# A change to a kernel

A Trainium2 kernel in raw Bass for eight cores. Each change is traced through the code before it is run; then its result is given, and at the end why.

## The inputs

From the reference program:

~~~python
kernel_name = 'mk_recurrent_d1_jaxref_1024_5ef590'
def setup_inputs(seed: int = 0):
    np.random.seed(seed)
    _w = jnp.asarray
    def _L0_attn_setup():
        import jax, jax.numpy as jnp
        import numpy as np
        B, L, D = (32, 2048, 1024)
        key = jax.random.key(seed)
        ks = jax.random.split(key, 6)
        x = jax.random.normal(ks[0], (B, L, D), dtype=jnp.float32)
        lam0 = jax.random.uniform(ks[1], (D,), minval=0.7, maxval=0.9, dtype=jnp.float32)
        lambda_log = jnp.log(lam0)
        gamma = jnp.ones((D,), dtype=jnp.float32)
        scale = 1.0 / np.sqrt(D)
        W_in = jax.random.normal(ks[2], (D, D), dtype=jnp.float32) * scale
        b_in = jnp.zeros((D,), dtype=jnp.float32)
        W_out = jax.random.normal(ks[3], (D, D), dtype=jnp.float32) * scale
        b_out = jnp.zeros((D,), dtype=jnp.float32)
        return {'x': x, 'lambda_log': lambda_log, 'gamma': gamma, 'W_in': W_in, 'b_in': b_in, 'W_out': W_out, 'b_out': b_out}
    _L0_attn_in = _L0_attn_setup()
    def _L0_ffn_setup():
        import jax, jax.numpy as jnp
        import numpy as np
        DIM = 1024
        HIDDEN = 3072
        SCALE = 1.0 / 127.0
        def _dequant(w_int, dtype):
            return w_int.astype(dtype) * jnp.asarray(SCALE, dtype)
        key = jax.random.key(seed)
        k_x, k_g, k_u, k_d = jax.random.split(key, 4)
        x = jax.random.normal(k_x, (4, 2048, DIM), dtype=jnp.float32)
        w_gate = jax.random.randint(k_g, (HIDDEN, DIM), -127, 128, dtype=jnp.int32)
        w_up = jax.random.randint(k_u, (HIDDEN, DIM), -127, 128, dtype=jnp.int32)
        w_down = jax.random.randint(k_d, (DIM, HIDDEN), -127, 128, dtype=jnp.int32)
        return {'x': x, 'w_gate': w_gate, 'w_up': w_up, 'w_down': w_down}
    _L0_ffn_in = _L0_ffn_setup()
    _d = {
        "L0_attn_x": _L0_attn_in["x"],
        "L0_attn_lambda_log": _L0_attn_in["lambda_log"],
        "L0_attn_gamma": _L0_attn_in["gamma"],
        "L0_attn_W_in": _L0_attn_in["W_in"],
        "L0_attn_b_in": _L0_attn_in["b_in"],
        "L0_attn_W_out": _L0_attn_in["W_out"],
        "L0_attn_b_out": _L0_attn_in["b_out"],
        "L0_ffn_w_gate": _L0_ffn_in["w_gate"],
        "L0_ffn_w_up": _L0_ffn_in["w_up"],
        "L0_ffn_w_down": _L0_ffn_in["w_down"],
    }
    _x0 = _d["L0_attn_x"]
    _d["L0_attn_x"] = jax.random.normal(jax.random.fold_in(jax.random.key(seed), 1), (2, 16384, 1024), dtype=_x0.dtype)
    del _x0
    return _d
~~~

## The kernel

This version passes the check below. Lines that stand in the diff are not repeated here, as marked.

~~~python
import contextlib
import numpy as np
import ml_dtypes
import concourse.bass as bass
# ... lines 5 to 10 stand in the diff
D = 1024
H = 3072
T = 512
NT = 8
NK = D // 128
NHC = H // 128
# ... lines 17 to 49 stand in the diff
    s_sb = sb("s_sb", [128, 4 * D], BF16)
# ... lines 51 to 485 stand in the diff
        def _(eng):
            tensor_prog(eng)
        @block.vector
        def _(eng):
            vector_prog(eng)
        @block.scalar
        def _(eng):
            scalar_prog(eng)
        @block.sync
        def _(eng):
            sync_prog(eng)
        @block.gpsimd
        def _(eng):
            gpsimd_prog(eng)
    ctx.close()
    return nc
def make_in_maps(inputs):
    x = np.ascontiguousarray(np.asarray(inputs["L0_attn_x"], dtype=np.float32))
    lam_log = np.asarray(inputs["L0_attn_lambda_log"], dtype=np.float32)
    gamma = np.asarray(inputs["L0_attn_gamma"], dtype=np.float32)
    w_in = np.asarray(inputs["L0_attn_W_in"], dtype=np.float32)
    b_in = np.asarray(inputs["L0_attn_b_in"], dtype=np.float32)
    w_out = np.asarray(inputs["L0_attn_W_out"], dtype=np.float32)
    b_out = np.asarray(inputs["L0_attn_b_out"], dtype=np.float32)
# ... lines 510 to 530 stand in the diff
    for core in range(8):
        b, q = core // 4, core % 4
        own = x[b, q * 4096:(q + 1) * 4096, :]
        if q > 0:
            warm = x[b, q * 4096 - WARM: q * 4096, :]
            mask = np.ones((128, 1), dtype=np.float32)
        else:
            warm = x[b, 0:WARM, :]
            mask = np.zeros((128, 1), dtype=np.float32)
        m = dict(shared)
        m["xe"] = np.ascontiguousarray(np.concatenate([warm, own], axis=0))
        m["mask"] = mask
        in_maps.append(m)
    return in_maps
def kernel(**inputs):
    nc = build_nc()
    in_maps = make_in_maps(inputs)
    res = run_bass_kernel_spmd(nc, in_maps, core_ids=list(range(8)))
    out = np.empty((2, 16384, D), dtype=np.float32)
    for core in range(8):
        b, q = core // 4, core % 4
        out[b, q * 4096:(q + 1) * 4096, :] = res.results[core]["out"]
    return out
~~~

## The check

Each version is built for the chip and then run in the instruction-level simulator with its race detector on. The run must end, and the outputs must be finite and agree with the reference within bounds. A version can fail by a data race, a semaphore race, a deadlock, NaN or inf, wrong values, a read of memory that it has not written, or a refusal by the build. The simulator fills memory that was never written with NaN and refuses most reads of bytes that still belong to an earlier tile. The race detector takes semaphore waits and drains, with what follows from them, as order. Queue order serves between TensorE's matmuls and transposes, except in the row-tile case below; on another engine it does not order a compute instruction's write after an earlier compute instruction's read, whatever the distance. It also counts as data races, when nothing orders them, two engines on one PSUM bank and 32-partition quadrant, reads included; two matmuls from different row tiles of one tiling mode into one bank and quadrant; and two Pool instructions in which different Q7 cores both read or both write the same 16 partitions, the cores being counted from each operand's start partition. A wait on an engine's compute instruction covers its earlier compute instructions. Most reads of SBUF or PSUM bytes last written under another tensor's name are refused, padding included.

## Change 1, to the kernel above

~~~diff
--- before.py
+++ after.py
@@ -5,6 +5,7 @@
 import concourse.mybir as mybir
 from concourse.bass_utils import run_bass_kernel_spmd
 F32 = mybir.dt.float32
+F16 = mybir.dt.float16
 BF16 = mybir.dt.bfloat16
 AF = mybir.ActivationFunctionType
 ALU = mybir.AluOpType
@@ -17,33 +18,36 @@
 NGU = H // 256
 WARM = 256
 QINV = 1.0 / 127.0
-NSETUP_A = 16 * 3
-NSETUP_S = 16 * 5
+NRING = 3
+NSETUP = 16 * 7
+BORD = (2, 3, 0, 1, 4, 5, 6, 7)
+C_WTR = 12
+C_WIN = 16
 def build_nc():
     nc = bass.Bass("TRN2", target_bir_lowering=False)
     di = lambda name, sh, dt=F32: nc.dram_tensor(name, sh, dt, kind="ExternalInput").ap()
     xe = di("xe", [NT * T + WARM, D])
-    win_t = di("win_t", [D, D])
-    wout_t = di("wout_t", [D, D])
-    wgu_t = di("wgu_t", [D, 2 * H], BF16)
-    wd_t = di("wd_t", [H, D], BF16)
+    win_t = di("win_t", [128, NK * D])
+    wout_t = di("wout_t", [128, NK * D])
+    wgu_t = di("wgu_t", [NGU * 128, NK * 512], F16)
+    wd_t = di("wd_t", [128, NHC * D], BF16)
     ll_h = di("ll", [128, NK])
     gam_h = di("gam", [128, NK])
     bin_h = di("bin", [128, NK])
     bout_h = di("bout", [1, D])
     mask_h = di("mask", [128, 1])
-    ident_h = di("ident", [128, 128])
-    ones_h = di("ones1", [1, 128], BF16)
+    ident_h = di("ident", [128, 128], F16)
+    eps_h = di("epsv", [128, 1])
     out_h = nc.dram_tensor("out", [NT * T, D], F32, kind="ExternalOutput").ap()
     ctx = contextlib.ExitStack()
     sb = lambda name, sh, dt: ctx.enter_context(nc.sbuf_tensor(name, sh, dt))
     winT = sb("winT", [128, NK * D], BF16)
     woutT = sb("woutT", [128, NK * D], BF16)
-    wgubuf = [sb(f"wgubuf{i}", [128, NK * 512], BF16) for i in range(2)]
+    wgubuf = [sb(f"wgubuf{i}", [128, NK * 512], F16) for i in range(NRING)]
     wdfull = sb("wdfull", [128, NHC * D], BF16)
     xbuf = [sb(f"xbuf{i}", [128, 4 * D], F32) for i in range(2)]
-    xnb = sb("xnb", [128, 4 * D], F32)
-    xnbT = sb("xnbT", [128, NK * T], BF16)
+    xnb = sb("xnb", [128, 4 * D], F16)
+    xnbT = sb("xnbT", [128, NK * T], F16)
     guT = sb("guT", [128, NK * T], BF16)
     hTb = guT
     carry = sb("carry", [128, NK], F32)
@@ -51,435 +55,484 @@
     hbT = sb("hbT", [128, NHC * T], BF16)
     siluT = [sb(f"siluT{i}", [128, T], BF16) for i in range(2)]
     gslab = [sb(f"gslab{i}", [128, T], BF16) for i in range(4)]
+    boutb = sb("boutb", [128, D], F32)
     stats = sb("stats", [128, 48], F32)
-    mv = sb("mv", [128, 8], F32)
-    sq4 = sb("sq4", [128, 4], F32)
-    rstd4 = sb("rstd4", [128, 4], F32)
-    negmr4 = sb("negmr4", [128, 4], F32)
+    statw = sb("statw", [128, 24], F32)
+    mv = sb("mv", [128, 12], F32)
+    sq6 = sb("sq6", [128, 6], F32)
+    rstd6 = sb("rstd6", [128, 6], F32)
+    negmr6 = sb("negmr6", [128, 6], F32)
     lam_sb = sb("lam_sb", [128, NK], F32)
     ll_sb = sb("ll_sb", [128, NK], F32)
     gam_sb = sb("gam_sb", [128, NK], F32)
     bin_sb = sb("bin_sb", [128, NK], F32)
     bgam_sb = sb("bgam_sb", [128, NK], F32)
-    bout_sb = sb("bout_sb", [1, D], F32)
-    bout_bf = sb("bout_bf", [1, D], BF16)
     mask_sb = sb("mask_sb", [128, 1], F32)
-    ident_sb = sb("ident_sb", [128, 128], F32)
-    ones_sb = sb("ones_sb", [1, 128], BF16)
-    eps_h = di_eps = nc.dram_tensor("epsv", [128, 1], F32,
-                                    kind="ExternalInput").ap()
+    ident_sb = sb("ident_sb", [128, 128], F16)
     eps_sb = sb("eps_sb", [128, 1], F32)
     dummy_sb = sb("dummy_sb", [128, 1], F32)
+    xw = xbuf[0]
+    xnw = xbuf[0][:, 2 * D:3 * D].bitcast(F16)
+    xnwT = s_sb[:, 0:NK * WARM].bitcast(F16)
+    guw = s_sb[:, NK * WARM:2 * NK * WARM]
     pb = [ctx.enter_context(nc.psum_tensor(f"pb{i}", [128, 512], F32))
           for i in range(8)]
+    pbh = [p[:, :].bitcast(F16) for p in pb]
     sem = lambda name: ctx.enter_context(nc.semaphore(name))
-    s_xw0, s_xw1, s_x1 = sem("s_xw0"), sem("s_xw1"), sem("s_x1")
+    s_x1 = [sem(f"s_x1_{j}") for j in range(4)]
+    s_xw = sem("s_xw")
     s_x = [sem("s_x_even"), sem("s_x_odd")]
-    s_seta, s_sets = sem("s_seta"), sem("s_sets")
+    s_set, s_bout = sem("s_set"), sem("s_bout")
     s_win, s_wout, s_wd = sem("s_win"), sem("s_wout"), sem("s_wd")
-    s_wgu = [sem("s_wgu0"), sem("s_wgu1")]
+    s_wgu = [sem(f"s_wgu{i}") for i in range(NRING)]
     s_out = [sem("s_out_even"), sem("s_out_odd")]
+    s_fin = sem("s_fin")
     s_tr, s_u, s_gate, s_up = sem("s_tr"), sem("s_u"), sem("s_gate"), sem("s_up")
     s_s, s_down = sem("s_s"), sem("s_down")
-    s_sqrt, s_ln, s_bout = sem("s_sqrt"), sem("s_ln"), sem("s_bout")
-    s_lam = sem("s_lam")
+    s_aggr, s_sqrt, s_rstd, s_ln = sem("s_aggr"), sem("s_sqrt"), sem("s_rstd"), sem("s_ln")
+    s_lam, s_bgam, s_r = sem("s_lam"), sem("s_bgam"), sem("s_r")
     s_tev_a, s_tev_v = sem("s_tev_a"), sem("s_tev_v")
     s_gu, s_gsilu, s_dsilu = sem("s_gu"), sem("s_gsilu"), sem("s_dsilu")
-    s_aggr, s_rstd, s_bgam = sem("s_aggr"), sem("s_rstd"), sem("s_bgam")
     s_scan, s_carry, s_h, s_sev = sem("s_scan"), sem("s_carry"), sem("s_h"), sem("s_sev")
-    s_comb_v, s_comb_p = sem("s_comb_v"), sem("s_comb_p")
-    DORD = (1, 0, 2, 3)
-    BORD = (2, 3, 0, 1, 4, 5, 6, 7)
-    n_tr = lambda k, kc: 8 * k + kc + 1
+    s_comb, s_comb_v = sem("s_comb"), sem("s_comb_v")
+    n_tr = lambda k, q: q + 1 if k == 1 else 5 + q if k == 0 else 4 * k - 1 + q
+    n_tev = lambda k, i: i + 1 if k == 1 else 3 if k == 0 else 2 * k + i
+    n_ln = lambda k, j: j + 1 if k == 1 else 5 + j if k == 0 else 4 * k - 1 + j
+    n_stat = lambda k, j: j + 1 if k == 1 else 5 if k == 0 else 4 + k
     n_u = lambda k, ec: 8 * k + ec + 1
     n_c = lambda k, c: NHC * (k - 1) + c + 1
     n_s = lambda k, b: 8 * (k - 1) + b + 1
-    n_down = lambda k, m: 4 * (k - 1) + DORD.index(m) + 1
-    n_ln = lambda k: 2 + 4 * k
-    n_tev = lambda k, kc: 4 * k + kc // 2 + 1
-    n_dsilu = lambda k, b: 8 * (k - 1) + BORD.index(b) + 1
-    s_tev = lambda kc: s_tev_v if kc % 2 else s_tev_a
+    n_r = lambda k, m: 4 * (k - 1) + m + 1
+    n_b = lambda k, b: 8 * (k - 1) + BORD.index(b) + 1
+    n_carry = lambda k: k + 1
     def width(k):
         return WARM if k == 0 else T
-    def blocks(k):
-        return 2 if k == 0 else 4
     def wait_x(eng, k):
         if k == 0:
-            eng.wait_ge(s_xw1, 16)
-        elif k == 1:
-            eng.wait_ge(s_x1, 16)
-        else:
+            eng.wait_ge(s_xw, 16)
+        elif k >= 2:
             eng.wait_ge(s_x[k % 2], 16 * (k // 2))
-    def wait_tev(eng, k, kc):
-        eng.wait_ge(s_tev(kc), n_tev(k, kc))
-    def wait_comb(eng, k, b):
-        eng.wait_ge(s_comb_p, 8 * (k - 1) + BORD.index(b) + 1)
     def x_src(k):
         r0 = WARM + (k - 1) * T
         return xe[r0:r0 + T, :].rearrange("(j p) c -> p j c", p=128)
     def x_dst(k):
         return xbuf[k % 2][:, :].rearrange("p (j c) -> p j c", c=D)
     def tensor_prog(eng):
-        eng.wait_ge(s_seta, NSETUP_A)
-        eng.wait_ge(s_sets, NSETUP_S)
-        for k in range(NT + 1):
+        def transpose_first():
+            for j in range(4):
+                eng.wait_ge(s_ln, n_ln(1, j))
+                for kc in range(NK):
+                    ins = eng.transpose(
+                        pbh[kc // 2][:, (kc % 2) * T + j * 128:(kc % 2) * T + (j + 1) * 128],
+                        xnb[:, j * D + kc * 128:j * D + (kc + 1) * 128],
+                        ident_sb[:, :])
+                    if j == 3 and kc % 2 == 1:
+                        ins.then_inc(s_tr, 1)
+        def transpose_warm():
+            eng.wait_ge(s_ln, n_ln(0, 1))
+            for kc in range(NK):
+                for j in range(2):
+                    ins = eng.transpose(
+                        pbh[kc // 4][:, (kc % 4) * WARM + j * 128:(kc % 4) * WARM + (j + 1) * 128],
+                        xnw[:, j * D + kc * 128:j * D + (kc + 1) * 128],
+                        ident_sb[:, :])
+                if kc % 4 == 3:
+                    ins.then_inc(s_tr, 1)
+        def transpose(k):
+            eng.wait_ge(s_ln, n_ln(k, 3))
+            for kc in range(NK):
+                if kc == 0:
+                    eng.wait_ge(s_dsilu, n_b(k - 1, 1))
+                    eng.wait_ge(s_up, n_c(k - 1, NHC - 1))
+                for j in range(4):
+                    ins = eng.transpose(
+                        pbh[kc // 2][:, (kc % 2) * T + j * 128:(kc % 2) * T + (j + 1) * 128],
+                        xnb[:, j * D + kc * 128:j * D + (kc + 1) * 128],
+                        ident_sb[:, :])
+                if kc % 2 == 1:
+                    ins.then_inc(s_tr, 1)
+        def project_in(k):
             tw = width(k)
-            jw = blocks(k)
-            eng.wait_ge(s_ln, n_ln(k))
-            if k == 1:
-                eng.wait_ge(s_gu, n_u(0, 7))
-            for kc in range(NK):
-                if kc >= 4:
-                    wait_tev(eng, k, kc - 4)
-                elif k >= 2:
-                    eng.wait_ge(s_dsilu, n_dsilu(k - 1, kc))
-                for j in range(jw):
-                    ins = eng.transpose(
-                        pb[kc % 4][:, j * 128:(j + 1) * 128],
-                        xnb[:, j * D + kc * 128: j * D + kc * 128 + 128],
-                        ident_sb[:, :])
-                ins.then_inc(s_tr, 1)
             if k == 0:
                 eng.wait_ge(s_win, 16)
             for ec in range(NK):
-                if ec == 0:
-                    wait_tev(eng, k, 4)
-                elif ec == 1:
-                    wait_tev(eng, k, 5)
-                else:
+                if ec >= 2:
                     eng.wait_ge(s_gu, n_u(k, ec - 2))
+                elif k == 1:
+                    eng.wait_ge(s_gu, n_u(0, 6 + ec))
                 for kc in range(NK):
-                    if ec == 0:
-                        wait_tev(eng, k, kc)
+                    if ec == 0 and k == 0 and kc % 4 == 0:
+                        eng.wait_ge(s_tev_v if kc else s_tev_a, n_tev(0, 0))
+                    if ec == 0 and k >= 2 and kc % 2 == 0:
+                        eng.wait_ge(s_tev_v if kc % 4 else s_tev_a, n_tev(k, kc // 4))
+                    rhs = (xnwT[:, kc * WARM:(kc + 1) * WARM] if k == 0
+                           else xnbT[:, kc * T:(kc + 1) * T])
                     ins = eng.matmul(
                         pb[ec % 2][:, 0:tw],
-                        winT[:, kc * D + ec * 128: kc * D + ec * 128 + 128],
-                        xnbT[:, kc * T: kc * T + tw],
-                        start=(kc == 0), stop=(kc == NK - 1))
+                        winT[:, kc * D + ec * 128:kc * D + ec * 128 + 128],
+                        rhs, start=(kc == 0), stop=(kc == NK - 1))
                 ins.then_inc(s_u, 1)
-            if k == 0:
-                continue
-            for g in range(NGU):
-                G = (k - 1) * NGU + g
-                eng.wait_ge(s_wgu[G % 2], 16 * (G // 2 + 1))
-                for cc in range(2):
-                    c = 2 * g + cc
-                    gb = 2 + 2 * (c % 2)
-                    ub = 3 + 2 * (c % 2)
-                    if c >= 2:
-                        eng.wait_ge(s_gsilu, n_c(k, c - 2))
-                        eng.wait_ge(s_h, n_c(k, c - 2))
-                    elif k >= 2:
-                        eng.wait_ge(s_dsilu, n_dsilu(k - 1, 3 if c == 0 else 5))
-                    for kc in range(NK):
-                        ins = eng.matmul(
-                            pb[gb][:, 0:512],
-                            wgubuf[G % 2][:, kc * 512 + cc * 128: kc * 512 + cc * 128 + 128],
-                            xnbT[:, kc * T:(kc + 1) * T],
-                            start=(kc == 0), stop=(kc == NK - 1))
-                    ins.then_inc(s_gate, 1)
-                    for kc in range(NK):
-                        ins = eng.matmul(
-                            pb[ub][:, 0:512],
-                            wgubuf[G % 2][:, kc * 512 + 256 + cc * 128: kc * 512 + 256 + cc * 128 + 128],
-                            xnbT[:, kc * T:(kc + 1) * T],
-                            start=(kc == 0), stop=(kc == NK - 1))
-                    ins.then_inc(s_up, 1)
+        def gate_up(k, c):
+            g, cc = c // 2, c % 2
+            G = (k - 1) * NGU + g
+            gb = 2 + 2 * cc
+            if cc == 0:
+                eng.wait_ge(s_wgu[G % NRING], 16 * (G // NRING + 1))
+            if c >= 2:
+                eng.wait_ge(s_gsilu, n_c(k, c - 2))
+            elif k >= 2:
+                eng.wait_ge(s_dsilu, n_b(k - 1, 3 if c == 0 else 5))
+            elif c == 0:
+                eng.wait_ge(s_tev_a, n_tev(1, 1))
+                eng.wait_ge(s_tev_v, n_tev(1, 1))
+            for kc in range(NK):
+                ins = eng.matmul(
+                    pb[gb][:, 0:512],
+                    wgubuf[G % NRING][:, kc * 512 + cc * 128:kc * 512 + cc * 128 + 128],
+                    xnbT[:, kc * T:(kc + 1) * T],
+                    start=(kc == 0), stop=(kc == NK - 1))
+            ins.then_inc(s_gate, 1)
+            if c >= 2:
+                eng.wait_ge(s_h, n_c(k, c - 2))
+            for kc in range(NK):
+                ins = eng.matmul(
+                    pb[gb + 1][:, 0:512],
+                    wgubuf[G % NRING][:, kc * 512 + 256 + cc * 128:kc * 512 + 256 + cc * 128 + 128],
+                    xnbT[:, kc * T:(kc + 1) * T],
+                    start=(kc == 0), stop=(kc == NK - 1))
+            ins.then_inc(s_up, 1)
+        def project_out(k):
             if k == 1:
                 eng.wait_ge(s_wout, 16)
-            eng.wait_ge(s_scan, n_u(k, 7))
-            eng.wait_ge(s_gu, n_u(k, NK - 1))
+            eng.wait_ge(s_gu, n_u(k, 7))
             for b in range(8):
                 m, n = b // 2, b % 2
                 if b >= 2:
                     eng.wait_ge(s_sev, n_s(k, b - 2))
-                eng.matmul(
-                    pb[b % 2][:, 0:512], ones_sb[0:1, :],
-                    bout_bf[0:1, n * 512:(n + 1) * 512],
-                    start=True, stop=False)
                 for kc in range(NK):
+                    if b == 0:
+                        eng.wait_ge(s_scan, n_u(k, kc))
                     ins = eng.matmul(
                         pb[b % 2][:, 0:512],
-                        hTb[:, kc * T + m * 128: kc * T + m * 128 + 128],
-                        woutT[:, kc * D + n * 512: kc * D + n * 512 + 512],
-                        start=False, stop=(kc == NK - 1))
+                        hTb[:, kc * T + m * 128:kc * T + m * 128 + 128],
+                        woutT[:, kc * D + n * 512:kc * D + n * 512 + 512],
+                        start=(kc == 0), stop=(kc == NK - 1))
                 ins.then_inc(s_s, 1)
-            eng.wait_ge(s_h, n_c(k, NHC - 1))
-            eng.wait_ge(s_gsilu, n_c(k, NHC - 1))
-            eng.wait_ge(s_wd, 64 * k)
-            for m in DORD:
-                if m == 0:
-                    eng.wait_ge(s_sev, n_s(k, 7))
-                if k >= 2:
-                    eng.wait_ge(s_dsilu, n_dsilu(k - 1, 2 * m + 1))
-                for c in range(NHC):
-                    for n in range(2):
-                        ins = eng.matmul(
-                            pb[2 * m + n][:, 0:512],
-                            hbT[:, c * T + m * 128: c * T + m * 128 + 128],
-                            wdfull[:, c * D + n * 512: c * D + n * 512 + 512],
-                            start=(c == 0), stop=(c == NHC - 1))
-                ins.then_inc(s_down, 1)
+        def down(k, b):
+            m, n = b // 2, b % 2
+            if k >= 2:
+                eng.wait_ge(s_dsilu, n_b(k - 1, b))
+            if b < 2:
+                eng.wait_ge(s_sev, n_s(k, 6 + b))
+            for c in range(NHC):
+                if k == 1 and c % 6 == 0 and b == BORD[0]:
+                    eng.wait_ge(s_wd, 16 * (c // 6 + 1))
+                if b == BORD[0] and c == 0:
+                    eng.wait_ge(s_h, n_c(k, NHC - 1))
+                ins = eng.matmul(
+                    pb[b][:, 0:512],
+                    hbT[:, c * T + m * 128:c * T + m * 128 + 128],
+                    wdfull[:, c * D + n * 512:c * D + n * 512 + 512],
+                    start=(c == 0), stop=(c == NHC - 1))
+            ins.then_inc(s_down, 1)
+        eng.wait_ge(s_set, NSETUP)
+        transpose_first()
+        for k in range(1, NT + 1):
+            if k >= 2:
+                project_in(k)
+            for c in range(NHC):
+                if k == 1 and c == C_WTR:
+                    transpose_warm()
+                if k == 1 and c == C_WIN:
+                    project_in(0)
+                    project_in(1)
+                gate_up(k, c)
+            project_out(k)
+            for b in BORD:
+                if b == 6 and k < NT:
+                    transpose(k + 1)
+                down(k, b)
     def scalar_prog(eng):
-        def sqrt(k):
-            if k == 0:
-                eng.wait_ge(s_seta, NSETUP_A)
-            eng.wait_ge(s_aggr, n_ln(k))
-            if k >= 1:
-                eng.wait_ge(s_rstd, k)
-            eng.drain()
-            nj = blocks(k)
-            eng.activation(sq4[:, 0:nj], mv[:, 1:2 * nj:2], AF.Sqrt,
+        def sqrt(k, j, w):
+            eng.wait_ge(s_aggr, n_stat(k, j))
+            if k >= 2:
+                eng.wait_ge(s_rstd, n_stat(k, j) - 1)
+            a = 4 if k == 0 else j
+            eng.activation(sq6[:, a:a + w], mv[:, 2 * a + 1:2 * (a + w):2], AF.Sqrt,
                            bias=eps_sb[:, 0:1]).then_inc(s_sqrt, 1)
-        def ln_apply(k):
-            p = k % 2
-            eng.wait_ge(s_rstd, k + 1)
-            wait_x(eng, k)
-            if k == 0:
-                eng.wait_ge(s_xw0, 16)
-            if k >= 2:
-                eng.wait_ge(s_sev, n_s(k - 1, 7))
-            elif k == 1:
-                eng.wait_ge(s_tr, n_tr(0, 7))
-            for j in range(blocks(k)):
-                eng.activation(
-                    xnb[:, j * D:(j + 1) * D], xbuf[p][:, j * D:(j + 1) * D],
-                    AF.Identity, bias=negmr4[:, j:j + 1],
-                    scale=rstd4[:, j:j + 1]).then_inc(s_ln, 1)
-            eng.activation(dummy_sb[:, :], eps_sb[:, :], AF.Silu)
-        def down_silu(k, bs):
-            for b in bs:
-                eng.wait_ge(s_down, n_down(k, b // 2))
-                if b >= 4:
-                    wait_comb(eng, k, b - 4)
-                    if k == NT and b % 2:
-                        eng.wait_ge(s_comb_v, (3, 1, 5, 7).index(b - 4) + 1)
-                elif k >= 2:
-                    wait_comb(eng, k - 1, 4 + b)
-                eng.activation(gslab[b % 4][:, :], pb[b][:, 0:512], AF.Silu,
-                               scale=QINV).then_inc(s_dsilu, 1)
-        sqrt(0)
-        ln_apply(0)
-        eng.wait_ge(s_seta, NSETUP_A)
-        eng.activation(lam_sb[:, :], ll_sb[:, :], AF.Exp).then_inc(s_lam, 1)
-        eng.wait_ge(s_sets, NSETUP_S)
-        eng.copy(bout_bf[:, :], bout_sb[:, :]).then_inc(s_bout, 1)
-        eng.drain()
-        for k in range(NT + 1):
+        def ln_apply(k, j):
+            eng.wait_ge(s_rstd, n_stat(k, j))
+            if k == 1:
+                eng.wait_ge(s_x1[j], 16)
+            else:
+                wait_x(eng, k)
+            if k >= 2:
+                eng.wait_ge(s_sev, n_s(k - 1, 2 * j + 1))
+            a = 4 + j if k == 0 else j
+            dst = xnw if k == 0 else xnb
+            eng.activation(
+                dst[:, j * D:(j + 1) * D], xbuf[k % 2][:, j * D:(j + 1) * D],
+                AF.Identity, bias=negmr6[:, a:a + 1],
+                scale=rstd6[:, a:a + 1]).then_inc(s_ln, 1)
+        def tr_evict(k):
+            for q in (0, 2):
+                eng.wait_ge(s_tr, n_tr(k, q))
+                eng.copy(xnbT[:, q * D:(q + 1) * D], pbh[q][:, :]).then_inc(s_tev_a, 1)
+        def gu(k):
             tw = width(k)
             if k >= 2:
-                eng.wait_ge(s_up, n_c(k - 1, NHC - 1))
-            elif k == 1:
-                eng.wait_ge(s_u, n_u(0, 7))
-            if k == 0:
-                sqrt(1)
-            for kc in range(0, NK, 2):
-                eng.wait_ge(s_tr, n_tr(k, kc))
-                eng.copy(xnbT[:, kc * T: kc * T + tw],
-                         pb[kc % 4][:, 0:tw]).then_inc(s_tev_a, 1)
-            if k >= 2:
-                down_silu(k - 1, (4, 5, 6, 7))
-            if k == 0:
-                ln_apply(1)
-                eng.wait_ge(s_bgam, 1)
-            if k >= 1:
-                eng.wait_ge(s_carry, k)
-            if k >= 2:
+                eng.wait_ge(s_carry, n_carry(k - 1))
                 eng.wait_ge(s_s, n_s(k - 1, 7))
+            dst = guw if k == 0 else guT
             for ec in range(NK):
                 eng.wait_ge(s_u, n_u(k, ec))
                 eng.activation(
-                    guT[:, ec * T: ec * T + tw], pb[ec % 2][:, 0:tw],
+                    dst[:, ec * tw:(ec + 1) * tw], pb[ec % 2][:, 0:tw],
                     AF.Identity, bias=bgam_sb[:, ec:ec + 1],
                     scale=gam_sb[:, ec:ec + 1]).then_inc(s_gu, 1)
-            if k == 0:
-                continue
+        def gate_silu(k, c):
+            eng.wait_ge(s_gate, n_c(k, c))
+            if c >= 2:
+                eng.wait_ge(s_h, n_c(k, c - 2))
+            eng.activation(
+                siluT[c % 2][:, :], pb[2 + 2 * (c % 2)][:, 0:512],
+                AF.Silu, scale=QINV).then_inc(s_gsilu, 1)
+        def down_silu(k, b):
+            i = BORD.index(b)
+            eng.wait_ge(s_down, n_b(k, b))
+            if k >= 2 or i >= 4:
+                eng.wait_ge(s_comb, n_b(k, b) - 4)
+            if k == NT and b == 7:
+                for h in range(2):
+                    eng.activation(gslab[i % 4][:, h * 256:(h + 1) * 256],
+                                   pb[b][:, h * 256:(h + 1) * 256], AF.Silu,
+                                   scale=QINV).then_inc(s_dsilu, 1)
+                return
+            eng.activation(gslab[i % 4][:, :], pb[b][:, 0:512], AF.Silu,
+                           scale=QINV).then_inc(s_dsilu, 1)
+        for src, dst in ((eps_h, eps_sb), (ident_h, ident_sb), (ll_h, ll_sb),
+                         (gam_h, gam_sb), (bin_h, bin_sb), (mask_h, mask_sb),
+                         ):
+            eng.dma_start(dst[:, :], src[:, :]).then_inc(s_set, 16)
+        eng.dma_start(boutb[:, :], bout_h[0:1, :].to_broadcast([128, D])).then_inc(s_set, 16)
+        eng.wait_ge(s_set, NSETUP)
+        eng.activation(lam_sb[:, :], ll_sb[:, :], AF.Exp).then_inc(s_lam, 1)
+        for j in range(4):
+            sqrt(1, j, 1)
+            ln_apply(1, j)
+        eng.activation(dummy_sb[:, :], eps_sb[:, :], AF.Silu)
+        tr_evict(1)
+        for k in range(1, NT + 1):
+            if k >= 2:
+                gu(k)
             for c in range(NHC):
-                eng.wait_ge(s_gate, n_c(k, c))
-                if c >= 2:
-                    eng.wait_ge(s_h, n_c(k, c - 2))
-                eng.activation(
-                    siluT[c % 2][:, :], pb[2 + 2 * (c % 2)][:, 0:512],
-                    AF.Silu, scale=QINV).then_inc(s_gsilu, 1)
+                if k == 1 and c == C_WTR:
+                    eng.wait_ge(s_tr, n_tr(0, 0))
+                    eng.copy(xnwT[:, 0:D], pbh[0][:, :]).then_inc(s_tev_a, 1)
+                if k == 1 and c == C_WIN:
+                    eng.wait_ge(s_bgam, 1)
+                    gu(0)
+                    gu(1)
+                gate_silu(k, c)
+                if k == 1 and c == 6:
+                    sqrt(0, 0, 2)
+                if k == 1 and c == 8:
+                    ln_apply(0, 0)
+                    ln_apply(0, 1)
             if k < NT:
-                sqrt(k + 1)
-                ln_apply(k + 1)
-            down_silu(k, (2, 3, 0, 1))
-            if k == NT:
-                down_silu(k, (4, 5, 6, 7))
+                sqrt(k + 1, 0, 4)
+                for j in range(4):
+                    ln_apply(k + 1, j)
+            eng.activation(dummy_sb[:, :], eps_sb[:, :], AF.Silu)
+            for b in BORD:
+                if b == 6 and k < NT:
+                    tr_evict(k + 1)
+                down_silu(k, b)
     def vector_prog(eng):
-        def ln_stats(k):
-            p = k % 2
-            if k == 0:
-                eng.wait_ge(s_xw0, 16)
-            else:
-                wait_x(eng, k)
+        def bn(k, j):
+            st = statw if k == 0 else stats
+            for h in range(2):
+                eng.bn_stats(
+                    st[:, j * 12 + 6 * h:j * 12 + 6 * h + 6],
+                    xbuf[k % 2][:, j * D + 512 * h:j * D + 512 * h + 512])
+        def aggr(k, j, w):
+            st = statw if k == 0 else stats
+            a = 4 if k == 0 else j
             eng.drain()
-            nj = blocks(k)
-            for j in range(nj):
-                if k == 0 and j == 1:
-                    eng.wait_ge(s_xw1, 16)
-                for h in range(2):
-                    eng.bn_stats(
-                        stats[:, j * 12 + 6 * h: j * 12 + 6 * h + 6],
-                        xbuf[p][:, j * D + 512 * h: j * D + 512 * h + 512])
-            eng.drain()
-            for j in range(nj):
-                eng.bn_aggr(mv[:, 2 * j:2 * j + 2],
-                            stats[:, j * 12:(j + 1) * 12]).then_inc(s_aggr, 1)
-            eng.wait_ge(s_sqrt, k + 1)
-            eng.reciprocal(rstd4[:, 0:nj], sq4[:, 0:nj])
+            for i in range(w):
+                ins = eng.bn_aggr(mv[:, 2 * (a + i):2 * (a + i) + 2],
+                                  st[:, (j + i) * 12:(j + i + 1) * 12])
+            ins.then_inc(s_aggr, 1)
+        def rstd(k, j, w):
+            a = 4 if k == 0 else j
+            eng.wait_ge(s_sqrt, n_stat(k, j))
+            eng.reciprocal(rstd6[:, a:a + w], sq6[:, a:a + w])
             eng.drain()
             eng.scalar_tensor_tensor(
-                negmr4[:, 0:nj], mv[:, 0:2 * nj:2], -1.0, rstd4[:, 0:nj],
-                ALU.mult, ALU.mult).then_inc(s_rstd, 1)
-        def scan(k, ec, tw):
+                negmr6[:, a:a + w], mv[:, 2 * a:2 * (a + w):2], -1.0,
+                rstd6[:, a:a + w], ALU.mult, ALU.mult).then_inc(s_rstd, 1)
+        def tr_evict(k):
+            for q in (1, 3):
+                eng.wait_ge(s_tr, n_tr(k, q))
+                eng.tensor_copy(xnbT[:, q * D:(q + 1) * D], pbh[q][:, :]).then_inc(s_tev_v, 1)
+        def scan(k, ec):
+            tw = width(k)
+            buf = guw if k == 0 else guT
             eng.wait_ge(s_gu, n_u(k, ec))
             init = 0.0 if k == 0 else carry[:, ec:ec + 1]
             eng.tensor_tensor_scan(
-                hTb[:, ec * T: ec * T + tw],
+                buf[:, ec * tw:(ec + 1) * tw],
                 lam_sb[:, ec:ec + 1].broadcast_to([128, tw]),
-                guT[:, ec * T: ec * T + tw],
+                buf[:, ec * tw:(ec + 1) * tw],
                 init, ALU.mult, ALU.add).then_inc(s_scan, 1)
-        def save_carry(k, tw):
+        def save_carry(k):
+            tw = width(k)
+            buf = guw if k == 0 else guT[:, :]
+            last = buf.rearrange("p (e t) -> p e t", t=tw)[:, :, tw - 1]
             eng.drain()
-            for ec in range(NK):
-                ins = eng.tensor_copy(carry[:, ec:ec + 1],
-                                      hTb[:, ec * T + tw - 1: ec * T + tw])
-            ins.then_inc(s_carry, 1)
-        for k in range(NT + 1):
-            tw = width(k)
             if k == 0:
-                ln_stats(0)
-                eng.wait_ge(s_sets, NSETUP_S)
-                eng.tensor_mul(bgam_sb[:, :], bin_sb[:, :],
-                               gam_sb[:, :]).then_inc(s_bgam, 1)
+                eng.tensor_scalar_mul(carry[:, :], last, mask_sb[:, 0:1]).then_inc(s_carry, 1)
+            else:
+                eng.tensor_copy(carry[:, :], last).then_inc(s_carry, 1)
+            eng.drain()
+        def hidden(k, c):
+            eng.wait_ge(s_up, n_c(k, c))
+            eng.wait_ge(s_gsilu, n_c(k, c))
+            eng.scalar_tensor_tensor(
+                hbT[:, c * T:(c + 1) * T], pb[3 + 2 * (c % 2)][:, 0:512],
+                QINV, siluT[c % 2][:, :], ALU.mult, ALU.mult).then_inc(s_h, 1)
+        def s_evict(k, b):
+            m, n = b // 2, b % 2
+            eng.wait_ge(s_s, n_s(k, b))
+            eng.wait_ge(s_r, n_r(k, m))
+            eng.tensor_tensor(
+                s_sb[:, m * D + n * 512:m * D + n * 512 + 512],
+                pb[b % 2][:, 0:512],
+                xnb[:, m * D + n * 512:m * D + n * 512 + 512],
+                ALU.add).then_inc(s_sev, 1)
+        eng.wait_ge(s_set, NSETUP)
+        eng.tensor_mul(bgam_sb[:, :], bin_sb[:, :], gam_sb[:, :]).then_inc(s_bgam, 1)
+        for j in range(4):
+            eng.wait_ge(s_x1[j], 16)
+            bn(1, j)
+            aggr(1, j, 1)
+            rstd(1, j, 1)
+        tr_evict(1)
+        for k in range(1, NT + 1):
+            for c in range(NHC):
+                if k == 1 and c == C_WTR:
+                    eng.wait_ge(s_tr, n_tr(0, 1))
+                    eng.tensor_copy(xnwT[:, D:2 * D], pbh[1][:, :]).then_inc(s_tev_v, 1)
+                if k == 1 and c == C_WIN:
+                    eng.wait_ge(s_lam, 1)
+                    for ec in range(NK):
+                        scan(0, ec)
+                    save_carry(0)
+                if k >= 2 and c == 0:
+                    eng.wait_ge(s_down, n_b(k - 1, 7))
+                hidden(k, c)
+                if k == 1 and c == 5:
+                    wait_x(eng, 0)
+                    bn(0, 0)
+                    bn(0, 1)
+                    aggr(0, 0, 2)
+                if k == 1 and c == 7:
+                    rstd(0, 0, 2)
+                if k == 1 and c >= C_WIN:
+                    scan(1, c - C_WIN)
+                elif k >= 2 and c % 3 == 1:
+                    scan(k, c // 3)
+                if k < NT and 17 <= c < 21:
+                    if c == 17:
+                        wait_x(eng, k + 1)
+                    bn(k + 1, c - 17)
+                if k < NT and c == 22:
+                    aggr(k + 1, 0, 4)
+            save_carry(k)
+            if k >= 2:
+                eng.wait_ge(s_comb, n_b(k - 1, 7))
+            else:
+                eng.wait_ge(s_u, n_u(0, 7))
+            for b in range(8):
+                if b == 2 and k < NT:
+                    rstd(k + 1, 0, 4)
+                s_evict(k, b)
+            if k < NT:
+                tr_evict(k + 1)
+            else:
+                eng.wait_ge(s_dsilu, n_b(k, 7) + 1)
+                blk = slice(3 * D + 768, 3 * D + 1024)
+                eng.tensor_mul(gslab[3][:, 256:512], gslab[3][:, 256:512], s_sb[:, blk])
                 eng.drain()
-                ln_stats(1)
-            elif k == 1:
-                eng.wait_ge(s_u, n_u(0, 7))
-            else:
-                eng.wait_ge(s_up, n_c(k - 1, NHC - 1))
-            for kc in range(1, NK, 2):
-                eng.wait_ge(s_tr, n_tr(k, kc))
-                eng.tensor_copy(xnbT[:, kc * T: kc * T + tw],
-                                pb[kc % 4][:, 0:tw]).then_inc(s_tev_v, 1)
+                eng.tensor_add(xbuf[k % 2][:, blk], xbuf[k % 2][:, blk],
+                               gslab[3][:, 256:512]).then_inc(s_comb_v, 1)
+    def sync_prog(eng):
+        for j in range(4):
+            r0 = WARM + j * 128
+            eng.dma_start(xbuf[1][:, j * D:(j + 1) * D],
+                          xe[r0:r0 + 128, :]).then_inc(s_x1[j], 16)
+        for G in range(NT * NGU):
+            if G >= NRING:
+                eng.wait_ge(s_up, 2 * (G - NRING) + 2)
+            g = G % NGU
+            eng.dma_start(wgubuf[G % NRING][:, :],
+                          wgu_t[g * 128:(g + 1) * 128, :]).then_inc(s_wgu[G % NRING], 16)
+        p = NT % 2
+        rows = slice((NT - 1) * T + 384, NT * T)
+        eng.wait_ge(s_comb, n_b(NT, 6))
+        eng.dma_start(out_h[rows, 0:512], xbuf[p][:, 3 * D:3 * D + 512]).then_inc(s_fin, 16)
+        eng.wait_ge(s_comb, n_b(NT, 7))
+        eng.wait_ge(s_comb_v, 1)
+        eng.dma_start(out_h[rows, 512:1024], xbuf[p][:, 3 * D + 512:4 * D]).then_inc(s_fin, 16)
+        eng.wait_ge(s_fin, 32)
+    def gpsimd_prog(eng):
+        def residual(k):
+            for m in range(4):
+                if m == 0:
+                    eng.wait_ge(s_tr, n_tr(k, 3))
+                blk = slice(m * D, (m + 1) * D)
+                eng.tensor_add(xnb[:, blk], xnb[:, blk], boutb[:, :]).then_inc(s_r, 1)
+        def combine(k, b):
+            p = k % 2
+            m, n = b // 2, b % 2
+            i = BORD.index(b)
+            w = 256 if k == NT and b == 7 else 512
+            blk = slice(m * D + n * 512, m * D + n * 512 + w)
+            eng.wait_ge(s_dsilu, n_b(k, b))
+            eng.tensor_mul(gslab[i % 4][:, 0:w], gslab[i % 4][:, 0:w], s_sb[:, blk])
             eng.drain()
-            if k >= 2:
-                eng.wait_ge(s_s, n_s(k - 1, 7))
-            if k == 0:
-                eng.wait_ge(s_lam, 1)
-                for ec in range(NK):
-                    scan(0, ec, tw)
-                save_carry(0, tw)
-                eng.drain()
-                eng.tensor_scalar_mul(carry[:, :], carry[:, :], mask_sb[:, 0:1])
-                eng.drain()
-                continue
-            if k >= 2:
-                eng.wait_ge(s_down, n_down(k - 1, 3))
-            for c in range(NHC):
-                eng.wait_ge(s_up, n_c(k, c))
-                eng.wait_ge(s_gsilu, n_c(k, c))
-                eng.scalar_tensor_tensor(
-                    hbT[:, c * T:(c + 1) * T], pb[3 + 2 * (c % 2)][:, 0:512],
-                    QINV, siluT[c % 2][:, :], ALU.mult, ALU.mult).then_inc(s_h, 1)
-                if c % 3 == 1:
-                    scan(k, c // 3, tw)
-            save_carry(k, tw)
+            eng.tensor_add(xbuf[p][:, blk], xbuf[p][:, blk],
+                           gslab[i % 4][:, 0:w]).then_inc(s_comb, 1)
             eng.drain()
-            if k >= 2:
-                wait_comb(eng, k - 1, 7)
-            if k == 1:
-                eng.wait_ge(s_ln, n_ln(1))
-            for b in range(8):
-                m, n = b // 2, b % 2
-                eng.wait_ge(s_s, n_s(k, b))
-                eng.tensor_tensor(
-                    s_sb[:, m * D + n * 512: m * D + n * 512 + 512],
-                    pb[b % 2][:, 0:512],
-                    xnb[:, m * D + n * 512: m * D + n * 512 + 512],
-                    ALU.add).then_inc(s_sev, 1)
-            if k < NT:
-                ln_stats(k + 1)
-            else:
-                for b in (3, 1, 5, 7):
-                    m, n = b // 2, b % 2
-                    eng.wait_ge(s_dsilu, n_dsilu(k, b))
-                    eng.tensor_mul(
-                        gslab[b % 4][:, :], gslab[b % 4][:, :],
-                        s_sb[:, m * D + n * 512: m * D + n * 512 + 512])
-                    eng.drain()
-                    eng.tensor_add(
-                        xbuf[k % 2][:, m * D + n * 512: m * D + n * 512 + 512],
-                        xbuf[k % 2][:, m * D + n * 512: m * D + n * 512 + 512],
-                        gslab[b % 4][:, :]).then_inc(s_comb_v, 1)
-                    eng.drain()
-    def sync_prog(eng):
-        def x0_half(half, s_half):
-            eng.dma_start(xbuf[0][:, half * D:(half + 1) * D],
-                          xe[half * 128:(half + 1) * 128, :]).then_inc(s_half, 16)
-        x0_half(0, s_xw0)
-        for src, dst in ((eps_h, eps_sb), (ll_h, ll_sb), (ident_h, ident_sb)):
-            eng.dma_start(dst[:, :], src[:, :]).then_inc(s_seta, 16)
-        x0_half(1, s_xw1)
-        eng.dma_start(x_dst(1), x_src(1)).then_inc(s_x1, 16)
-        for src, dst in ((gam_h, gam_sb), (bin_h, bin_sb), (bout_h, bout_sb),
-                         (mask_h, mask_sb), (ones_h, ones_sb)):
-            eng.dma_start(dst[:, :], src[:, :]).then_inc(s_sets, 16)
-        for k in range(1, NT + 1):
-            for g in range(NGU):
-                G = (k - 1) * NGU + g
-                if G >= 2:
-                    eng.wait_ge(s_up, 2 * (G - 2) + 2)
-                src = wgu_t[:, g * 512:(g + 1) * 512].rearrange(
-                    "(kc p) h -> p kc h", p=128)
-                dst = wgubuf[G % 2][:, :].rearrange("p (kc h) -> p kc h", h=512)
-                eng.dma_start(dst, src).then_inc(s_wgu[G % 2], 16)
-    def gpsimd_prog(eng):
-        def wd_load():
-            for g in range(4):
-                src = wd_t[g * 768:(g + 1) * 768, :].rearrange(
-                    "(c p) d2 -> p c d2", p=128)
-                dst = wdfull[:, g * 6 * D:(g + 1) * 6 * D].rearrange(
-                    "p (c d2) -> p c d2", d2=D)
-                eng.dma_start(dst, src).then_inc(s_wd, 16)
-        eng.dma_start(winT[:, :].rearrange("p (kc e) -> p kc e", e=D),
-                      win_t.rearrange("(kc p) e -> p kc e", p=128)).then_inc(s_win, 16)
-        eng.wait_ge(s_win, 16)
-        eng.dma_start(woutT[:, :].rearrange("p (kc e) -> p kc e", e=D),
-                      wout_t.rearrange("(kc p) e -> p kc e", p=128)).then_inc(s_wout, 16)
-        wd_load()
-        eng.wait_ge(s_ln, n_ln(0))
-        eng.wait_ge(s_rstd, 1)
+        for j in range(4):
+            eng.wait_ge(s_x1[j], 16)
+        eng.dma_start(xw[:, 0:2 * D].rearrange("p (j c) -> p j c", c=D),
+                      xe[0:WARM, :].rearrange("(j p) c -> p j c", p=128)).then_inc(s_xw, 16)
+        eng.dma_start(winT[:, :], win_t[:, :]).then_inc(s_win, 16)
+        eng.wait_ge(s_set, NSETUP)
+        residual(1)
+        eng.wait_ge(s_tr, n_tr(0, 1))
         eng.dma_start(x_dst(2), x_src(2)).then_inc(s_x[0], 16)
+        eng.dma_start(woutT[:, :], wout_t[:, :]).then_inc(s_wout, 16)
+        for g in range(4):
+            eng.wait_ge(s_up, n_c(1, C_WIN + g))
+            eng.dma_start(wdfull[:, g * 6 * D:(g + 1) * 6 * D],
+                          wd_t[:, g * 6 * D:(g + 1) * 6 * D]).then_inc(s_wd, 16)
         for k in range(1, NT + 1):
             p = k % 2
-            for b in (BORD if k < NT else (2, 0, 4, 6)):
+            if k >= 2:
+                residual(k)
+            for b in BORD:
                 m, n = b // 2, b % 2
-                blk = slice(m * D + n * 512, m * D + n * 512 + 512)
-                eng.wait_ge(s_dsilu, n_dsilu(k, b))
-                eng.tensor_mul(gslab[b % 4][:, :], gslab[b % 4][:, :], s_sb[:, blk])
-                eng.drain()
-                ins = eng.tensor_add(xbuf[p][:, blk], xbuf[p][:, blk], gslab[b % 4][:, :])
-                if k < NT:
-                    ins.then_inc(s_comb_p, 1)
-                else:
-                    ins.then_inc(s_comb_p, 2)
-                eng.drain()
-                if b % 2 == 1 or k == NT:
-                    if k == NT:
-                        eng.wait_ge(s_comb_v, (3, 1, 5, 7).index(b + 1) + 1)
+                combine(k, b)
+                if n == 1 and not (k == NT and m == 3):
                     eng.dma_start(
-                        out_h[(k - 1) * T + m * 128: (k - 1) * T + m * 128 + 128, :],
+                        out_h[(k - 1) * T + m * 128:(k - 1) * T + m * 128 + 128, :],
                         xbuf[p][:, m * D:(m + 1) * D]).then_inc(s_out[p], 16)
-                    if m == 0 and k < NT:
-                        eng.wait_ge(s_down, n_down(k, 3))
-                        wd_load()
             if k + 2 <= NT:
                 eng.wait_ge(s_out[p], 64 * ((k + 1) // 2))
                 eng.dma_start(x_dst(k + 2), x_src(k + 2)).then_inc(s_x[p], 16)
-        eng.wait_ge(s_out[0], 64 * (NT // 2))
+        eng.wait_ge(s_out[0], 64 * (NT // 2) - 16)
         eng.wait_ge(s_out[1], 64 * (NT // 2))
     with nc.Block() as block:
         @block.tensor
@@ -510,21 +563,23 @@
     wg = np.asarray(inputs["L0_ffn_w_gate"])
     wu = np.asarray(inputs["L0_ffn_w_up"])
     wd = np.asarray(inputs["L0_ffn_w_down"])
-    bf = ml_dtypes.bfloat16
+    def rows_of_partitions(w):
+        n = w.shape[0] // 128
+        return np.ascontiguousarray(
+            w.reshape(n, 128, w.shape[1]).transpose(1, 0, 2).reshape(128, -1))
+    gu = np.concatenate([wg.T.reshape(NK, 128, NGU, 256),
+                         wu.T.reshape(NK, 128, NGU, 256)], axis=3)
+    gu = gu.transpose(2, 1, 0, 3).reshape(NGU * 128, NK * 512)
     shared = {
-        "win_t": np.ascontiguousarray(w_in.T),
-        "wout_t": np.ascontiguousarray(w_out.T),
-        "wgu_t": np.ascontiguousarray(np.concatenate(
-            [np.ascontiguousarray(wg.T).reshape(D, NGU, 256),
-             np.ascontiguousarray(wu.T).reshape(D, NGU, 256)],
-            axis=2).reshape(D, 2 * H)).astype(bf),
-        "wd_t": np.ascontiguousarray(wd.T).astype(bf),
+        "win_t": rows_of_partitions(w_in.T),
+        "wout_t": rows_of_partitions(w_out.T),
+        "wgu_t": np.ascontiguousarray(gu).astype(np.float16),
+        "wd_t": rows_of_partitions(wd.T).astype(ml_dtypes.bfloat16),
         "ll": np.ascontiguousarray(lam_log.reshape(NK, 128).T),
         "gam": np.ascontiguousarray(gamma.reshape(NK, 128).T),
         "bin": np.ascontiguousarray(b_in.reshape(NK, 128).T),
         "bout": np.ascontiguousarray(b_out.reshape(1, D)),
-        "ident": np.eye(128, dtype=np.float32),
-        "ones1": np.ones((1, 128), dtype=bf),
+        "ident": np.eye(128, dtype=np.float16),
         "epsv": np.full((128, 1), 1e-5, dtype=np.float32),
     }
     in_maps = []
~~~

### Trace

1. The diff in order.
- Header: `F16`, `NRING = 3`, `NSETUP = 16 * 7`, `BORD`, `C_WTR`, `C_WIN`.
- Inputs are re-laid out per partition; `wgubuf`, `xnb`, `xnbT` become F16; `boutb`, `statw` and views `xnw`, `xnwT`, `guw`, `pbh` appear.
- Semaphores: four `s_x1`, three `s_wgu`, new `s_r`, `s_comb`, `s_fin`; index functions rewritten.
- Tensor: warm-up moves inside k=1, transposes of k+1 go between downs, and `s_wd` waits become `16 * (c // 6 + 1)`.
- Scalar, vector: statistics, evictions and the last block are split anew.
- Sync, Pool: setup moves to the scalar queue, `residual` is new, `wdfull` is loaded once in four DMAs.
- Host: weights permuted to match.

2. Space per partition. winT and woutT 32768, ring 24576, wdfull 49152, xbuf 32768, xnb, xnbT, guT and s_sb 32768, hbT 24576, siluT 2048, gslab 4096, boutb 4096: 206848. Small tensors add about 870, giving about 207.7 thousand of about 212,800. It fits.

3. Layouts and operands. `pbh[kc // 2]` holds kc=2q at 0 and kc=2q+1 at 512, and the copy goes to `xnbT[:, q * D:(q + 1) * D]`, so kc begins at kc*512. Warm: four kc of 256 in each of two banks, matching `xnwT`. The transposes write runs of 128 F16 elements from 4-byte starts, the form in which each element lands at its own address. Pool never touches PSUM. `project_in` mixes BF16 weights with F16 data; the Trainium skill does not say that this pair is refused. The casting loads of winT and woutT stay on Pool, where casts belong.

4. Counts. `n_tr`: k=1 gives 1..4, k=0 gives 5,6, k=2 begins at 7. `n_tev`: 1,2; 3; 4,5. `n_ln`: 1..4; 5,6; 7... `n_stat`: 1..4; 5; 6. These match the program order in which warm-up follows the first transposes.

5. Does the warm-up deadlock? Vector aggregates after hidden(5); scalar's sqrt follows gate_silu(6); vector's rstd follows hidden(7); scalar's `ln_apply(0)` follows gate_silu(8), which needs only h(6). PE's `transpose_warm` at c=12 then sees s_ln=6. Project_in(0) and (1) at c=16 meet `gu(0)`, `gu(1)` at scalar's c=16. No cycle there.

6. Does the x2 load overwrite warm data? Pool waits `s_tr` ≥ 6, after PE has read `xnw`; PE waited on `s_ln` 6, which follows scalar's reads and, through sqrt and aggr, vector's reads. `s_evict` for k=1 overwrites `xnwT` only after `s_u` n_u(0,7); guw was read by vector itself before drains. Ordered.

7. Bank reuse. For k≥2 transposes use pb0..3 after `s_dsilu` n_b(k-1,1), the fourth of BORD, so b=2,3,0,1 are evicted. `project_in` waits on both evictors through kc=0,2,4,6 before gates use pb2, pb3. Down b=2..5 waits for h(23), which follows gsilu(23); b=0,1 wait on `s_sev` 7 and 8. No conflict found.

8. `xnb`: `residual` waits for all transposes of k, `s_evict` waits `s_r`, and `ln_apply(k+1, j)` waits `s_sev` for 2j+1. `gslab`: scalar waits `s_comb` four behind. At NT, b=7, vector reads its own `s_sb` write after `s_dsilu`, which lies after `s_sev` 8 through PE's down b=1. Closed.

9. DMA semaphores. `s_set` is waited only at 112, all seven loads. `s_x1` has one semaphore per block. For `s_wgu`, G=3 is issued only once `s_up` ≥ 2, after PE waited for slot 0's first load, so increments are separated. `s_out[0]` ends at 3*64+48=240, which is `64 * (NT // 2) - 16`; its earlier waits ask for complete totals. `s_fin` is waited at 32 of 32.

10. `s_wd`. Pool runs, for g=0..3, `eng.wait_ge(s_up, n_c(1, C_WIN + g))` then a DMA with `.then_inc(s_wd, 16)`. The waits are for s_up 17, 18, 19, 20: progress of PE's up matmuls. None asks for the previous load's completion. So loads 0 to 3 may all be in flight, each adding 16 to one semaphore.

PE at k=1, b=2 does `eng.wait_ge(s_wd, 16 * (c // 6 + 1))`: 16 at c=0, 32 at c=6, 48 at c=12, 64 at c=18. Is 16 necessarily load 0? The DMA page of the Trainium skill says DMAs through one queue are not ordered in completion and that with two in flight on one semaphore a lower threshold can be met by the later one's increments; it asks for one semaphore per in-flight slot.

11. Does something else order the loads? Between g=0 and g=1 Pool waits only on PE's c=17, and PE does not look at `s_wd` before down. At PE's first wait all four DMAs have been issued, as h(23) follows up(23). So the value 16 can come from load 1, or from a mix, while `wdfull[:, 0:6 * D]` is still being written. The 32 and 48 waits have the same gap; only 64 names a unique set. The removed code asked `64 * k`, a complete total. The c=0 matmul comes after the wait for 16 alone, so its read of wdfull is not ordered after load 0 either. The suspicion stands.

12. Weighing. Banks, counts, space and deadlock close. The new partial waits on `s_wd` have several unordered increments that can meet them, in program structure and on every schedule, and the wait comes before the dependent wdfull read. The forecast is a semaphore race at `s_wd`, with the wdfull data race as its shadow. The doubt is whether the detector takes loads from one Pool queue as ordered.

Verdict before the run: it fails with a semaphore race (chance of passing: 27 in 100).

### Result

The version failed with a semaphore race.

~~~text
SemaphoreRace: PE (I-767) waits for semaphore $111 s_wd >= 16, which can be met by Pool (I-9310) (incremented it to 16) and also by Pool (I-9316) (incremented it to 64): on hardware the wait may pass after either.
~~~

## Trying a fix

Steps 10 and 11 found this fault. PE's wait I-767 is the `c == 0` wait for `s_wd` 16; Pool's I-9310 (to 16) and I-9316 (to 64) are the first and fourth loads of `wdfull`. Each load needs its own semaphore, which keeps the staged start.

~~~diff
--- before.py
+++ after.py
@@ -84,5 +84,6 @@
     s_x = [sem("s_x_even"), sem("s_x_odd")]
     s_set, s_bout = sem("s_set"), sem("s_bout")
-    s_win, s_wout, s_wd = sem("s_win"), sem("s_wout"), sem("s_wd")
+    s_win, s_wout = sem("s_win"), sem("s_wout")
+    s_wd = [sem(f"s_wd{g}") for g in range(4)]
     s_wgu = [sem(f"s_wgu{i}") for i in range(NRING)]
     s_out = [sem("s_out_even"), sem("s_out_odd")]
@@ -227,5 +228,5 @@
             for c in range(NHC):
                 if k == 1 and c % 6 == 0 and b == BORD[0]:
-                    eng.wait_ge(s_wd, 16 * (c // 6 + 1))
+                    eng.wait_ge(s_wd[c // 6], 16)
                 if b == BORD[0] and c == 0:
                     eng.wait_ge(s_h, n_c(k, NHC - 1))
@@ -518,5 +519,5 @@
             eng.wait_ge(s_up, n_c(1, C_WIN + g))
             eng.dma_start(wdfull[:, g * 6 * D:(g + 1) * 6 * D],
-                          wd_t[:, g * 6 * D:(g + 1) * 6 * D]).then_inc(s_wd, 16)
+                          wd_t[:, g * 6 * D:(g + 1) * 6 * D]).then_inc(s_wd[g], 16)
         for k in range(1, NT + 1):
             p = k % 2
~~~

Each of the four semaphores gains 16 exactly once, so a wait for 16 names one load, and that load fills columns `c` = 6g to 6g+5, the ones read next. Later `k` never reload `wdfull`. The patch adds three semaphores and no SBUF bytes. The other shared DMA counts, `s_set`, `s_out` and `s_fin`, are awaited only at complete totals. What remains is a fault that the first report hid, perhaps in numerics; a pass is likely. Chance of passing: 88 in 100.

The patched version passed the check.

The pass confirms that one semaphore per load removes the race; it proves nothing on a chip, where the patched version was not run. The patch cures the fault and gives up nothing: the loads still start in stages and may overlap. The try's "Each load needs its own semaphore" is too strict: one semaphore would also serve if Pool waited for each load to complete before it issued the next, but then the loads could not overlap. The forecast's "The other shared DMA counts" leaves out `s_wgu` and `s_x`, awaited at growing counts, with each later load held back by other waits. No other printed place needs mending.

## Why change 1 failed

A count names a DMA only where no other DMA in flight can supply it. The passing kernel also issued four such loads at a time, but waited for `64 * k`, the total of every load issued up to then. The change kept the shared semaphore and waited for parts of the total.

A chip is exposed as well: the Trainium skill's DMA page says that DMAs in flight can fill each other's count, with stale data measured on trn2.

The trace in hindsight. Step 10 found the deciding lines. One statement in step 11 is false: "At PE's first wait all four DMAs have been issued, as h(23) follows up(23)". In `down` the `s_h` wait stands after the `s_wd` wait, and no wait makes Pool issue all four loads before PE reaches it. PE's 24 increments of `s_up` at k=1 let Pool pass its waits for 17 to 20; they do not show that it has done so. The race needs only that several loads can be in flight, so the finding holds. The result settles the doubt in step 12: for this wait the detector does not take the increments of these four loads from one Pool queue as ordered. The data race named there as a shadow is absent from the patched version.

To carry over. When a wait for the total of several DMAs on one semaphore is split into waits for parts of it, check for each such wait that every load which it does not count lands its increments only after that wait, or only after the loads that it counts have completed, or else counts on another semaphore.
